# A change to a kernel

A Trainium2 kernel in raw Bass. Each change is traced through the code before it is run; then its result is given, and at the end why.

## The inputs

From the reference program:

~~~python
kernel_name = 'mk_recurrent_d1_jaxref_r8_2fecbe'
_drawn_inputs = setup_inputs
def setup_inputs(seed: int=0):
    np.random.seed(seed)
    _w = jnp.asarray
    def _L0_attn_setup():
        import jax, jax.numpy as jnp
        import numpy as np
        D = 128
        H = 16
        HD = D // H
        EPS = 1e-06
        def rms_norm(x, w):
            xf = x.astype(jnp.float32)
            rms = jnp.sqrt(jnp.mean(xf * xf, axis=-1, keepdims=True) + EPS)
            return (xf / rms * w.astype(jnp.float32)).astype(x.dtype)
        key = jax.random.key(seed)
        ks = jax.random.split(key, 6)
        B, S = (2, 256)
        x = jax.random.normal(ks[0], (B, S, D), dtype=jnp.float32)
        Wqkv = jax.random.normal(ks[1], (3 * D, D), dtype=jnp.float32) * (1.0 / np.sqrt(D))
        bqkv = jax.random.normal(ks[2], (3 * D,), dtype=jnp.float32) * 0.02
        Wproj = jax.random.normal(ks[3], (D, D), dtype=jnp.float32) * (1.0 / np.sqrt(D))
        bproj = jax.random.normal(ks[4], (D,), dtype=jnp.float32) * 0.02
        qn_w = jnp.ones((HD,), dtype=jnp.float32)
        kn_w = jnp.ones((HD,), dtype=jnp.float32)
        return {'x': x, 'Wqkv': Wqkv, 'bqkv': bqkv, 'Wproj': Wproj, 'bproj': bproj, 'qn_w': qn_w, 'kn_w': kn_w}
    _L0_attn_in = _L0_attn_setup()
    def _L0_ffn_setup():
        import jax, jax.numpy as jnp
        import numpy as np
        DIM = 128
        HIDDEN = 384
        SCALE = 1.0 / 127.0
        def _dequant(w_int, dtype):
            return w_int.astype(dtype) * jnp.asarray(SCALE, dtype)
        key = jax.random.key(seed)
        k_x, k_g, k_u, k_d = jax.random.split(key, 4)
        x = jax.random.normal(k_x, (4, 256, DIM), dtype=jnp.float32)
        w_gate = jax.random.randint(k_g, (HIDDEN, DIM), -127, 128, dtype=jnp.int32)
        w_up = jax.random.randint(k_u, (HIDDEN, DIM), -127, 128, dtype=jnp.int32)
        w_down = jax.random.randint(k_d, (DIM, HIDDEN), -127, 128, dtype=jnp.int32)
        return {'x': x, 'w_gate': w_gate, 'w_up': w_up, 'w_down': w_down}
    _L0_ffn_in = _L0_ffn_setup()
    _d = {'L0_attn_x': _L0_attn_in['x'], 'L0_attn_Wqkv': _L0_attn_in['Wqkv'], 'L0_attn_bqkv': _L0_attn_in['bqkv'], 'L0_attn_Wproj': _L0_attn_in['Wproj'], 'L0_attn_bproj': _L0_attn_in['bproj'], 'L0_attn_qn_w': _L0_attn_in['qn_w'], 'L0_attn_kn_w': _L0_attn_in['kn_w'], 'L0_ffn_w_gate': _L0_ffn_in['w_gate'], 'L0_ffn_w_up': _L0_ffn_in['w_up'], 'L0_ffn_w_down': _L0_ffn_in['w_down']}
    _x0 = _d['L0_attn_x']
    _d['L0_attn_x'] = jax.random.normal(jax.random.fold_in(jax.random.key(seed), 1), (4, 1024, 128), dtype=_x0.dtype)
    del _x0
    return _d
def setup_inputs(seed=0):
    import zlib
    import numpy as np
    out = dict(_drawn_inputs(seed))
    spreads = {'L0_attn_qn_w': (1.0, 0.2), 'L0_attn_kn_w': (1.0, 0.2)}
    factors = {}
    for name, (base, spread) in spreads.items():
        noise = np.random.default_rng([zlib.crc32(name.encode()), seed]).standard_normal(out[name].shape)
        drawn = base * np.exp(spread * noise) if base else spread * noise
        out[name] = jnp.asarray(drawn.astype(out[name].dtype))
    for name, factor in factors.items():
        out[name] = (out[name] * factor).astype(out[name].dtype)
    return out
~~~

## The kernel

This version passes the check below. Parts that the changes do not touch are left out, as marked.

~~~python
from contextlib import ExitStack
import concourse.bass as bass
from concourse import mybir
F32 = mybir.dt.float32
BF16 = mybir.dt.bfloat16
I32 = mybir.dt.int32
U32 = mybir.dt.uint32
ALU = mybir.AluOpType
ACT = mybir.ActivationFunctionType
AX_X = mybir.AxisListType.X
AX_XY = mybir.AxisListType.XY
P = 128
D = 128
H = 16
HD = D // H
HIDDEN = 384
HC = HIDDEN // P
B, S = 4, 1024
UNIT = 512
T = UNIT // P
UNITS = B * S // UNIT
QUADS = H // 4
KT = S // P
STEPS = QUADS * KT
GROUPS = 2 * STEPS
PARTS = 3
ROWS = PARTS * PARTS * HD
KROWS = ROWS + PARTS
SRING = 3
PRING = 8
VW = 32
BLOCKS = UNIT // VW
LN_EPS = 1e-5
RMS_EPS = 1e-6
W_SCALE = 1.0 / 127.0
SCORE_SCALE = HD ** -0.5
SAFE_BOUND = 60.0
RSQRT_MAGIC = 1597463007.0
POST_JOBS = [(2, "proj", 0)]
PREP_JOBS = [(3, "xT", 0), (7, "qkv", 0), (8, "qkv", 1), (9, "qkv", 2), (10, "qkv", 3), (19, "kT", 1), (20, "qT", 0)]
FFN_JOBS = [(4, "gate", 0), (5, "gate", 1), (6, "gate", 2), (12, "up", 0), (14, "up", 1), (16, "up", 2),
            (28, "down", 0)]
DOWN_STEPS = {22: 0, 24: 1, 26: 2, 28: 3}
FIRST_JOBS = [(0, "xT", 0)] + [(1 + t, "qkv", t) for t in range(T)] + [(5, "qT", 0), (6, "kT", 1), (7, "down", 0), (8, "down", 1)]
SECOND_JOBS = [(0, "xT", 0)] + [(1 + t, "qkv", t) for t in range(T)] + [(5, "kT", 1), (6, "qT", 0)]
TANH_GATE_GROUP = 16
TANH_Y_GROUP = 60
LATE_TANH_GROUP = 8
LATE_G2_STEP = 6
X_STATS_STEPS = (11, 17, 24)
RMS_STEPS = {12: 0, 13: 1, 14: 2, 15: 3, 16: 4}
class Jobs:
    def __init__(self, jobs, before):
        self.order = [(name, arg) for _, name, arg in sorted(jobs)]
        self.steps = [step for step, _, _ in sorted(jobs)]
        self.before = before
    def free(self, name, arg=0):
        return self.before + self.order.index((name, arg))
    def filled(self, name, arg=0):
        return self.before + self.order.index((name, arg)) + 1
    def at(self, step):
        return [job for job, s in zip(self.order, self.steps) if s == step]
def jobs_of(post, prep, before):
    return Jobs(POST_JOBS * post + (PREP_JOBS + FFN_JOBS) * prep, before)
N_PREP, N_POST, N_FIRST = len(PREP_JOBS), len(POST_JOBS), len(FIRST_JOBS)
N_NEXT = N_PREP + len(FFN_JOBS)
LAST_JOBS = Jobs(POST_JOBS, N_FIRST + (UNITS - 2) * N_NEXT + (UNITS - 1) * N_POST)
def slot_of(g):
    return 1 if g == GROUPS - 1 else g % SRING
def last_user(g):
    slot = slot_of(g)
    return next(k for k in range(g - 1, g - 6, -1) if slot_of(k % GROUPS) == slot)
def attention_ffn(nc, x, WqkvT, bqkv, WprojT, bproj, qn_w, kn_w, w_gateT, w_upT, w_downT, out, force_general=False):
    with ExitStack() as ctx:
        def sb(name, shape, dt=F32):
            return ctx.enter_context(nc.sbuf_tensor(name, shape, dt))
        def sem(name):
            return ctx.enter_context(nc.semaphore(name))
        q_rows = nc.dram_tensor("q_rows", (UNITS, H, HD, PARTS, UNIT), BF16, kind="Internal").ap()
        k_rows = nc.dram_tensor("k_rows", (B, PARTS, HD, H, S), BF16, kind="Internal").ap()
        shifts = nc.dram_tensor("shifts", (UNITS, PARTS, H, UNIT), BF16, kind="Internal").ap()
        scores = ctx.enter_context(nc.psum_tensor("scores", [P, SRING, 2, 512], F32))
        heads_o = ctx.enter_context(nc.psum_tensor("heads_o", [P, UNIT], F32))
        misc = ctx.enter_context(nc.psum_tensor("misc", [P, 512], F32))
# ... lines 85 to 96 left out
        norm_w = sb("norm_w", [P, 2])
# ... lines 98 to 126 left out
        class Workspace:
            def __init__(self, tag, room, bank, n, parts=None):
                self.bank = bank
                self.xn = room(tag + "xn", [P, T, D])
                self.xT = room(tag + "xT", [P, UNIT])
                self.qk = room(tag + "qk", [P, T, 2 * D])
                self.sq = room(tag + "sq", [P, T, 2 * D])
                self.qkn = self.sq
                self.full = room(tag + "full", [P, UNIT])
                self.rest = room(tag + "rest", [P, UNIT])
                self.parts = room(tag + "parts", [P, 2, PARTS, UNIT], BF16) if parts is None else parts
                self.rs_t, self.rs_y = rs_t[:, n, :], rs_y[:, n, :]
        gate = sb("gate", [P, HC, UNIT])
# ... lines 140 to 153 left out
        class Sems:
            def __init__(self, tag, early=0):
                self.early = early
                self.filled = sem(tag + "filled")
                self.free = sem(tag + "free")
                self.xn_ready = sem(tag + "xn_ready")
                self.sq_ready = sem(tag + "sq_ready")
                self.rms_ready = sem(tag + "rms_ready")
                self.qkn_ready = sem(tag + "qkn_ready")
                self.k_split = sem(tag + "k_split")
                self.q_split = sem(tag + "q_split")
                self.k_stored = sem(tag + "k_stored")
                self.q_stored = sem(tag + "q_stored")
        def tile(name, shape, dt=F32):
            return sb(name, shape, dt)[:]
        misc_ap = misc[:]
        first_ws = Workspace("a_", tile, misc_ap, 0)
        second_ws = Workspace("b_", early_room, scores[:, 0, 0, :], 1, second_parts)
        assert early_at[0] <= PRING * 2 * UNIT
        banks = scores[:].rearrange("p a b c -> p (a b) c")
        gate_banks = banks[:, 1:1 + HC, :]
        up_banks = [banks[:, 4, :], banks[:, 5, :], heads_o[:]]
        main = Sems("")
        second = Sems("b_")
        general = Sems("g_", early=1)
        ffn_filled = sem("ffn_filled")
        ffn_free = sem("ffn_free")
        full_ready = sem("full_ready")
        part_ready = sem("part_ready")
        attn_ready = sem("attn_ready")
        norm_loaded = sem("norm_loaded")
        w_loaded = sem("w_loaded")
        ffn_loaded = sem("ffn_loaded")
        x_first = sem("x_first")
        x_rest = sem("x_rest")
        ident_zero = sem("ident_zero")
        ident_ready = sem("ident_ready")
        ring_set = sem("ring_set")
        ones_set = sem("ones_set")
        zeros_set = sem("zeros_set")
        w_ready = sem("w_ready")
        bound_ready = sem("bound_ready")
        shifts_zero = sem("shifts_zero")
# ... lines 197 to 213 left out
        K_STORED = PARTS * 16
        Q_STORED = 16
        W_DMAS = 4
        FFN_DMAS = 5
        HEAD_DMAS = 2 * PARTS
        KQ_DMAS = 2 * PARTS + 1
        ENGINES = 5
        x_v = x.rearrange("b (t p) c -> p (b t) c", p=P)
        out_v = out.rearrange("b (u t p) c -> (b u) p t c", p=P, t=T)
        def need(engine, semaphore, value):
            if not isinstance(value, int) or value > 0:
                engine.wait_ge(semaphore, value)
        block = ctx.enter_context(nc.Block())
        def run_bodies(engine, body):
            before = N_FIRST
            body(0, jobs_of(0, 1, before), post=False, prep=True, first=True)
            before += N_NEXT
            step = N_NEXT + N_POST
            with engine.Fori(0, UNITS - 3) as k:
                body(k + 1, jobs_of(1, 1, k * step + before), post=True, prep=True, first=False)
            before += (UNITS - 3) * step
            with engine.Fori(0, 2) as k:
                body(k + UNITS - 2, jobs_of(1, 0, k * N_POST + before), post=True, prep=False, first=False)
        first_jobs, second_jobs = Jobs(FIRST_JOBS, 0), Jobs(SECOND_JOBS, 0)
        def general_path(engine, run):
            engine.wait_ge(bound_ready, 1)
            flag = engine.value_load(unsafe[0:1, 0:1], min_val=0, max_val=1)
            with engine.If(flag > 0):
                run()
                engine.wait_ge(g_over, ENGINES)
        @block.sync
        def _(sp):
# ... lines 246 to 252 left out
            def store_k(u, p, ws, s):
                sp.wait_ge(s.k_split, p + 1)
                for c in range(PARTS):
                    dst = k_rows[bass.ds(u // 2, 1), c, :, :, bass.ds(u % 2 * UNIT, UNIT)]
                    sp.dma_start(dst.rearrange("b d h s -> h d (b s)"), ws.parts[:, 1, c, :]).then_inc(s.k_stored, 16)
            def store_q(u, p, ws, s):
                sp.wait_ge(s.q_split, p + 1)
                sp.dma_start(q_rows[bass.ds(u, 1)].rearrange("u h d r s -> (u h d) r s"), ws.parts[:, 0, :, :]
                             ).then_inc(s.q_stored, 16)
            def load_q(i, heads, slot, n, done):
                src = q_rows[bass.ds(i, 1), heads, :, :, :].rearrange("u h d r s -> (u d r) h s")
                for c in range(PARTS):
                    sp.dma_start(q_ring[c * PARTS * HD:(c + 1) * PARTS * HD, slot, 0:n, :], src).then_inc(done, 16)
            def load_k(i, heads, slot, n, done):
                src = k_rows[bass.ds(i // 2, 1), :, :, heads, :].rearrange("b c d h s -> (b c d) h s")
                for r in range(PARTS):
                    sp.dma_start(k_ring[r:ROWS:PARTS, slot, 0:n, :], src).then_inc(done, 16)
            def load_shifts(i, q, done):
                sp.dma_start(q_ring[ROWS:KROWS, q, :, :], shifts[bass.ds(i, 1), :, 4 * q:4 * q + 4, :].rearrange(
                    "u a h s -> (u a) h s")).then_inc(done, 16)
            def load_quads(i, quads, first=False):
                for q in quads:
                    if not first:
                        sp.wait_ge(probs_used, (i - 1) * STEPS + KT * (q + 1))
                    heads = slice(4 * q, 4 * q + 4)
                    load_k(i, heads, q, 4, kq_loaded[q])
                    load_q(i, heads, q, 4, kq_loaded[q])
                    load_shifts(i, q, kq_loaded[q])
            def store_out(i):
                sp.wait_ge(out_ready, i + 1)
                sp.dma_start(out_v[bass.ds(i, 1)].rearrange("a p t c -> p (a t) c"), joined_x[:]).then_inc(out_stored, 16)
            sp.wait_ge(shifts_zero, 16)
            def run_general():
                sp.sem_inc(general.k_stored, K_STORED)
                sp.sem_inc(general.q_stored, Q_STORED)
                sp.sem_inc(g_stored, PARTS * 16)
                with sp.Fori(0, UNITS) as u:
                    store_k(u, u, first_ws, general)
                    store_q(u, u, first_ws, general)
                sp.wait_ge(general.k_stored, (UNITS + 1) * K_STORED)
                sp.wait_ge(general.q_stored, (UNITS + 1) * Q_STORED)
                with sp.Fori(0, UNITS) as u:
                    with sp.Fori(0, H) as h:
                        n = u * H + h
                        load_k(u, bass.ds(h, 1), 0, 1, g_loaded)
                        load_q(u, bass.ds(h, 1), 0, 1, g_loaded)
                        sp.wait_ge(g_shift, n + 2)
                        dst = shifts[bass.ds(u, 1), :, bass.ds(h, 1), :].rearrange("u a h (t p) -> p (u a h) t", p=P)
                        for a in range(PARTS):
                            sp.dma_start(dst[:, a, :], shift_parts[:, a, :], allow_slow_non_contiguous=True
                                         ).then_inc(g_stored, 16)
                sp.wait_ge(g_stored, (UNITS * H + 1) * PARTS * 16)
                sp.drain().then_inc(g_over, 1)
# ... lines 306 to 309 left out
            sp.wait_ge(ones_set, 1)
            sp.wait_ge(main.q_stored, Q_STORED)
            load_q(0, slice(0, 4), 0, 4, kq_loaded[0])
            load_shifts(0, 0, kq_loaded[0])
            sp.wait_ge(second.k_stored, K_STORED)
            sp.wait_ge(main.k_stored, K_STORED)
            load_k(0, slice(0, 4), 0, 4, kq_loaded[0])
            load_quads(0, range(1, QUADS), first=True)
            store_q(1, 0, second_ws, second)
            def body(i, jobs, post, prep, first):
                if not first:
                    sp.wait_ge(main.k_stored, (i + 1) * K_STORED if prep else (UNITS - 1) * K_STORED)
                    sp.wait_ge(main.q_stored, i * Q_STORED)
                    load_quads(i, range(QUADS))
                if post:
                    store_out(i - 1)
                if prep:
                    store_k(i + 2, i + 1, first_ws, main)
                    store_q(i + 2, i + 1, first_ws, main)
                if first:
                    sp.wait_ge(second.q_stored, Q_STORED)
            run_bodies(sp, body)
            store_out(UNITS - 1)
            sp.wait_ge(out_stored, (UNITS + 1) * 16)
            sp.wait_ge(main.k_stored, (UNITS - 1) * K_STORED)
            sp.wait_ge(main.q_stored, (UNITS - 1) * Q_STORED)
        @block.gpsimd
        def _(pool):
# ... lines 338 to 347 left out
            pool.wait_ge(ffn_loaded, FFN_DMAS * 16)
            nc.gpsimd.tensor_scalar(w_ffn[:], w_int, W_SCALE, None, ALU.mult).then_inc(w_ready, 1)
            def square(jobs, ws, s):
                pool.wait_ge(s.free, jobs.filled("qkv", T - 1) + s.early)
                nc.gpsimd.tensor_tensor(ws.sq, ws.qk, ws.qk, ALU.mult).then_inc(s.sq_ready, 1)
            def norm(p, ws, s):
                pool.wait_ge(s.rms_ready, p + 1)
                heads = ws.qk.rearrange("p t (h d) -> p (t h) d", d=HD)
                nc.gpsimd.tensor_tensor(ws.qkn.rearrange("p t (h d) -> p (t h) d", d=HD), heads,
                                        ws.rs_y.unsqueeze(2).broadcast_to(heads.shape), ALU.mult
                                        ).then_inc(s.qkn_ready, 1)
            def other_parts(n, m, ws, done):
                pool.wait_ge(part_ready, n + 1)
                nc.gpsimd.tensor_tensor(ws.rest, ws.full, ws.parts[:, m, 0, :], ALU.subtract)
                pool.drain()
                nc.gpsimd.tensor_copy(ws.parts[:, m, 1, :], ws.rest)
                pool.drain()
                nc.gpsimd.tensor_tensor(ws.parts[:, m, 2, :], ws.rest, ws.parts[:, m, 1, :], ALU.subtract
                                        ).then_inc(done, 1)
            def load_v(i, first):
                for q in range(QUADS):
                    if not first:
                        pool.wait_ge(probs_used, (i - 1) * STEPS + KT * (q + 1))
                        pool.sem_inc(v_turns, 1)
                    for t in range(KT):
                        src = v_all[:, bass.ds(i // 2 * KT + t, 1), 4 * q * HD:4 * (q + 1) * HD]
                        move = nc.gpsimd.tensor_copy(v_ring[:, q, t, :, 0:HD],
                                                     src.rearrange("p t (h d) -> p (t h) d", d=HD))
                    move.then_inc(v_loaded[q], 1)
            def run_general():
                with pool.Fori(0, UNITS) as u:
                    square(Jobs(PREP_JOBS, u * N_PREP), first_ws, general)
                    norm(u, first_ws, general)
                pool.drain().then_inc(g_over, 1)
            general_path(pool, run_general)
            pool.wait_ge(ones_set, 1)
            pool.wait_ge(main.free, first_jobs.filled("qkv", T - 1))
            pool.wait_ge(second.free, second_jobs.filled("qkv", T - 1))
            load_v(0, first=True)
            norm(0, first_ws, main)
            norm(0, second_ws, second)
            other_parts(1, 1, second_ws, second.k_split)
            other_parts(3, 0, second_ws, second.q_split)
            def body(i, jobs, post, prep, first):
                if not first:
                    load_v(i, first)
                if prep:
                    square(jobs, first_ws, main)
                    norm(i + 1, first_ws, main)
            run_bodies(pool, body)
        @block.tensor
        def _(pe):
            def transposed(bank, tiles):
                for t, tile in enumerate(tiles):
                    last = nc.tensor.transpose(bank[:, t * P:(t + 1) * P], tile, ident[:])
                return last
            def prep_job(name, arg, p, jobs, ws, s):
                need(pe, s.free, jobs.free(name, arg) + s.early)
                if name == "xT":
                    pe.wait_ge(s.xn_ready, p + 1)
                    last = transposed(ws.bank, [ws.xn[:, t, :] for t in range(T)])
                elif name == "qkv":
                    last = nc.tensor.matmul(ws.bank[:, 0:3 * D], ws.xT[:, arg * P:(arg + 1) * P], wqkv[:],
                                            start=True, stop=True)
                else:
                    pe.wait_ge(s.qkn_ready, p + 1)
                    last = transposed(ws.bank, [ws.qkn[:, t, arg * D:(arg + 1) * D] for t in range(T)])
                last.then_inc(s.filled, 1)
            def ffn_job(name, arg, jobs):
                need(pe, main.free, jobs.free(name, arg))
                w = w_ffn[:, 0 if name == "gate" else 1, arg * P:(arg + 1) * P]
                nc.tensor.matmul(misc_ap, w, first_ws.xT, start=True, stop=True).then_inc(main.filled, 1)
            def down(tiles, jobs, arg=0):
                if tiles[0] == 0:
                    pe.wait_ge(main.free, jobs.free("down", arg))
                for t in tiles:
                    for c in range(HC):
                        last = nc.tensor.matmul(misc[:, t * D:(t + 1) * D], gate[:, c, t * P:(t + 1) * P],
                                                w_ffn[:, 2, c * D:(c + 1) * D], start=c == 0, stop=c == HC - 1)
                if tiles[-1] == T - 1:
                    last.then_inc(main.filled, 1)
            def project(i, jobs):
                need(pe, main.free, jobs.free("proj"))
                pe.wait_ge(attn_ready, i)
                for t in range(T):
                    last = nc.tensor.matmul(misc[:, t * D:(t + 1) * D], attnT[:, t * P:(t + 1) * P], wproj[:],
                                            start=True, stop=True)
                last.then_inc(main.filled, 1)
            pe.wait_ge(ident_ready, 1)
            pe.wait_ge(w_loaded, W_DMAS * 16)
            def run_general():
                with pe.Fori(0, UNITS) as u:
                    jobs = Jobs(PREP_JOBS, u * N_PREP)
                    for name, arg in jobs.order:
                        prep_job(name, arg, u, jobs, first_ws, general)
                with pe.Fori(0, UNITS * H) as n:
                    pe.wait_ge(g_loaded, (n + 1) * (HEAD_DMAS * 16))
                    for t in range(T):
                        if t < 2:
                            pe.wait_ge(g_shift, n + 1)
                        else:
                            pe.wait_ge(g_max, n * T + t - 1)
                        for half in range(2):
                            last = nc.tensor.matmul(scores[:, t % 2, half, :], q_ring[0:ROWS, 0, 0, t * P:(t + 1) * P],
                                                    k_ring[0:ROWS, 0, 0, half * 512:(half + 1) * 512],
                                                    start=True, stop=True)
                        last.then_inc(g_scores, 1)
                pe.drain().then_inc(g_over, 1)
            general_path(pe, run_general)
            def first_job(name, arg):
                prep_job(name, arg, 0, first_jobs, first_ws, main)
            def second_job(name, arg):
                prep_job(name, arg, 0, second_jobs, second_ws, second)
            def early_hidden(unit, which, banks):
                for c in range(HC):
                    last = nc.tensor.matmul(banks[c], w_ffn[:, which, c * P:(c + 1) * P],
                                            (first_ws, second_ws)[unit].xT, start=True, stop=True)
                last.then_inc(ffn_filled, 1)
# ... lines 466 to 468 left out
            for t in range(T):
                first_job("qkv", t)
                second_job("qkv", t)
            pe.wait_ge(w_ready, 1)
            early_hidden(0, 0, gates)
            early_hidden(0, 1, up_banks)
            first_job("qT", 0)
            second_job("kT", 1)
            first_job("kT", 1)
            pe.wait_ge(ffn_free, 1)
            early_hidden(1, 0, gates)
            second_job("qT", 0)
            pe.wait_ge(ffn_free, 2)
            down(range(T), first_jobs)
            early_hidden(1, 1, up_banks)
            pe.wait_ge(ffn_free, 4)
            down(range(T), first_jobs, 1)
            def score_group(g, i, first):
                q, t, pair = g // (2 * KT), g // 2 % KT, g % 2
                if first and g == 0:
                    pe.wait_ge(second.free, N_PREP)
                if g % (2 * KT) == 0:
                    pe.wait_ge(kq_loaded[q], (i + 1) * (KQ_DMAS * 16))
                if not first or last_user(g) >= 0:
                    pe.wait_ge(probs_ready, i * GROUPS + last_user(g) + 1)
                for k in range(2):
                    j = 2 * pair + k
                    last = nc.tensor.matmul(scores[:, slot_of(g), k, :], k_ring[:, q, j, t * P:(t + 1) * P],
                                            q_ring[:, q, j, :], start=True, stop=True)
                last.then_inc(scores_ready, 1)
            def weigh_v(n, i):
                q, t = n // KT, n % KT
                if t == 0:
                    pe.wait_ge(v_loaded[q], i + 1)
                    need(pe, o_free, i * QUADS + q)
                pe.wait_ge(probs_ready, i * GROUPS + 2 * n + 2)
                for j in range(4):
                    last = nc.tensor.matmul(heads_o[j * VW:(j + 1) * VW, :], v_ring[:, q, t, j, :],
                                            probs[:, (2 * n + j // 2) % PRING, j % 2, :],
                                            start=t == 0, stop=t == KT - 1)
                last.then_inc(probs_used, 1)
            def body(i, jobs, post, prep, first):
                score_group(0, i, first)
                for n in range(STEPS):
                    score_group(2 * n + 1, i, first)
                    if not prep and n < STEPS - 1:
                        score_group(2 * n + 2, i, first)
                    if n > 0:
                        weigh_v(n - 1, i)
                    elif post:
                        weigh_v(STEPS - 1, i - 1)
                    if prep and n < STEPS - 1:
                        score_group(2 * n + 2, i, first)
                    for name, arg in jobs.at(n):
                        if (n, name, arg) in PREP_JOBS:
                            prep_job(name, arg, i + 1, jobs, first_ws, main)
                        elif name == "proj":
                            project(i, jobs)
                        elif name != "down":
                            ffn_job(name, arg, jobs)
                    if prep and n in DOWN_STEPS:
                        down([DOWN_STEPS[n]], jobs)
            run_bodies(pe, body)
            weigh_v(STEPS - 1, UNITS - 1)
            project(UNITS, LAST_JOBS)
        @block.scalar
        def _(act):
            act.dma_start(norm_rows[0:1, 0, :], qn_w[0:1, 0:HD]).then_inc(norm_loaded, 16)
            act.dma_start(norm_rows[0:1, 1, :], kn_w[0:1, 0:HD]).then_inc(norm_loaded, 16)
            act.dma_start(wqkv[:], WqkvT).then_inc(w_loaded, 16)
            act.dma_start(bqkv_b[:], bqkv.partition_broadcast(P)).then_inc(w_loaded, 16)
            act.dma_start(norm_w[:, 0:1], qn_w.rearrange("a p -> p a")).then_inc(w_loaded, 16)
            act.dma_start(norm_w[:, 1:2], kn_w.rearrange("a p -> p a")).then_inc(w_loaded, 16)
            act.dma_start(w_int[:, 0, :], w_gateT).then_inc(ffn_loaded, 16)
            act.dma_start(w_int[:, 1, :], w_upT).then_inc(ffn_loaded, 16)
# ... lines 544 to 546 left out
            def run_general():
                act.drain().then_inc(g_over, 1)
            general_path(act, run_general)
            def square(jobs, ws, s):
                act.wait_ge(s.free, jobs.filled("qkv", T - 1))
                nc.scalar.activation(ws.sq, ws.qk, ACT.Square).then_inc(s.sq_ready, 1)
            def early_gate_tanh(unit):
                act.wait_ge(ffn_filled, 2 * unit + 1)
                need(act, ffn_free, 2 * unit)
                nc.scalar.activation(tanh_gate[:], gate_banks, ACT.Tanh, scale=0.5).then_inc(gate_tanh_done, 1)
            def gate_tanh(jobs):
                act.wait_ge(main.free, jobs.filled("gate", HC - 1))
                nc.scalar.activation(tanh_gate[:], gate[:], ACT.Tanh, scale=0.5).then_inc(gate_tanh_done, 1)
            def y_tanh(jobs, arg=0):
                act.wait_ge(main.free, jobs.filled("down", arg))
                nc.scalar.activation(tanh_y[:], y[:], ACT.Tanh, scale=0.5).then_inc(y_tanh_done, 1)
            def first_part(n, m, ws):
                act.wait_ge(full_ready, n + 1)
                nc.scalar.activation(ws.parts[:, m, 0, :], ws.full, ACT.Copy).then_inc(part_ready, 1)
            square(first_jobs, first_ws, main)
            square(second_jobs, second_ws, second)
# ... lines 568 to 572 left out
            y_tanh(first_jobs)
            act.wait_ge(second.q_split, 1)
            def body(i, jobs, post, prep, first):
                for g in range(GROUPS):
                    if g == TANH_GATE_GROUP and prep:
# ... lines 578 to 589 left out
        def _(dve):
            def rsqrt(x_, y_, t_, piece=None):
                if piece in (None, 0):
                    nc.vector.tensor_scalar(t_.bitcast(U32), x_.bitcast(U32), 1, None, ALU.logical_shift_right)
                    dve.drain()
                    last = nc.vector.tensor_scalar(y_.bitcast(I32), t_.bitcast(I32), -1.0, RSQRT_MAGIC,
                                                   ALU.mult, ALU.add)
                    dve.drain()
                for step in (1, 2, 3):
                    if piece in (None, step):
                        nc.vector.scalar_tensor_tensor(t_, y_, -0.5, y_, ALU.mult, ALU.mult)
                        dve.drain()
                        nc.vector.tensor_tensor(t_, t_, x_, ALU.mult)
                        dve.drain()
                        last = nc.vector.scalar_tensor_tensor(y_, t_, 1.5, y_, ALU.add, ALU.mult)
                        dve.drain()
                return last
            def x_sums(tiles):
                for t in tiles:
                    nc.vector.bn_stats(stats[:, t, :], x_all[:, t, :])
                dve.drain()
                for t in tiles:
                    nc.vector.bn_aggr(mv[:, t, :], stats[:, t, :])
                dve.drain()
            def x_rsqrt(tiles):
                n = len(tiles)
                some = slice(tiles[0], tiles[0] + n)
                nc.vector.tensor_scalar(rs_x[:, 0, 0:n], mv[:, some, 1], LN_EPS, None, ALU.add)
                dve.drain()
                rsqrt(rs_x[:, 0, 0:n], ln_r[:, some], rs_t[:, 0, 0:n])
            def norm_x(u, ws, s):
                for t in range(T):
                    tile = bass.ds(u * T + t, 1)
                    last = nc.vector.tensor_scalar(ws.xn[:, t:t + 1, :], x_all[:, tile, :],
                                                   mv[:, tile, 0:1].rearrange("p a b -> p (a b)"), ln_r[:, tile],
                                                   ALU.subtract, ALU.mult)
                last.then_inc(s.xn_ready, 1)
            def sum_squares(p, ws, s):
                dve.wait_ge(s.sq_ready, p + 1)
                nc.vector.tensor_reduce(ws.rs_t, ws.sq.rearrange("p t (h d) -> p (t h) d", d=HD), AX_X, ALU.add)
                dve.drain()
            def rms(piece, p, s):
                x_, y_, t_ = rs_x[:, 0, :], rs_y[:, 0, :], rs_t[:, 0, :]
                if piece == 0:
                    sum_squares(p, first_ws, s)
                elif piece == 1:
                    nc.vector.tensor_scalar(x_, t_, 1.0 / HD, RMS_EPS, ALU.mult, ALU.add)
                    dve.drain()
                    rsqrt(x_, y_, t_, 0)
                else:
                    rsqrt(x_, y_, t_, piece - 1)
                    if piece == 4:
                        nc.vector.engine_nop().then_inc(s.rms_ready, 1)
            def weighted(m, ws):
                return nc.vector.tensor_scalar(ws.full, ws.bank, norm_w[:, m:m + 1], None, ALU.mult)
            def other_parts(m, ws):
                nc.vector.tensor_tensor(ws.rest, ws.full, ws.parts[:, m, 0, :], ALU.subtract)
                dve.drain()
                nc.vector.tensor_copy(ws.parts[:, m, 1, :], ws.rest)
                dve.drain()
                return nc.vector.tensor_tensor(ws.parts[:, m, 2, :], ws.rest, ws.parts[:, m, 1, :], ALU.subtract)
            def split(m, ws, free, done):
                weighted(m, ws).then_inc(free, 1)
                dve.drain()
                nc.vector.tensor_copy(ws.parts[:, m, 0, :], ws.full)
                dve.drain()
                other_parts(m, ws).then_inc(done, 1)
            def prep_job(name, arg, u, p, jobs, ws, s):
                dve.wait_ge(s.filled, jobs.filled(name, arg))
                if name == "xT":
                    nc.vector.tensor_copy(ws.xT, ws.bank).then_inc(s.free, 1)
                elif name == "qkv":
                    nc.vector.tensor_tensor(ws.qk[:, arg, :], ws.bank[:, 0:2 * D], bqkv_b[:, 0:2 * D], ALU.add)
                    nc.vector.tensor_tensor(v_all[:, bass.ds(u * T + arg, 1), :],
                                            ws.bank[:, 2 * D:3 * D].unsqueeze(1),
                                            bqkv_b[:, 2 * D:3 * D].unsqueeze(1), ALU.add).then_inc(s.free, 1)
                elif name == "kT":
                    need(dve, s.k_stored, (p + s.early) * K_STORED)
                    split(arg, ws, s.free, s.k_split)
                else:
                    need(dve, s.q_stored, (p + s.early) * Q_STORED)
                    split(arg, ws, s.free, s.q_split)
            def ffn_job(name, arg, u, jobs):
                dve.wait_ge(main.filled, jobs.filled(name, arg))
                if name == "gate":
                    nc.vector.tensor_copy(gate[:, arg, :], misc_ap).then_inc(main.free, 1)
                elif name == "up":
                    dve.wait_ge(gate_tanh_done, u + 1)
                    nc.vector.scalar_tensor_tensor(tanh_gate[:, arg, :], tanh_gate[:, arg, :], 1.0, gate[:, arg, :],
                                                   ALU.add, ALU.mult)
                    dve.drain()
                    nc.vector.scalar_tensor_tensor(gate[:, arg, :], tanh_gate[:, arg, :], 0.5, misc_ap,
                                                   ALU.mult, ALU.mult).then_inc(main.free, 1)
                else:
                    nc.vector.tensor_copy(y[:], misc_ap).then_inc(main.free, 1)
            def early_gates(unit):
                dve.wait_ge(gate_tanh_done, unit + 1)
                nc.vector.scalar_tensor_tensor(tanh_gate[:], tanh_gate[:], 1.0, gate_banks, ALU.add, ALU.mult
                                               ).then_inc(ffn_free, 1)
                dve.drain()
            def early_ups(unit):
                dve.wait_ge(ffn_filled, 2 * unit + 2)
                for c in range(HC):
                    last = nc.vector.scalar_tensor_tensor(gate[:, c, :], tanh_gate[:, c, :], 0.5, up_banks[c],
                                                          ALU.mult, ALU.mult)
                last.then_inc(ffn_free, 1)
            def gate_of_y(u):
                dve.wait_ge(y_tanh_done, u + 1)
                tiles = [t[:].rearrange("p (t c) -> p t c", t=T) for t in (tanh_y, y)]
                nc.vector.scalar_tensor_tensor(g2_all[:, bass.ds(u * T, T), :], tiles[0], 1.0, tiles[1],
                                               ALU.add, ALU.mult)
                dve.drain()
            def take_heads(q, i):
                dve.wait_ge(probs_used, i * STEPS + KT * (q + 1))
                nc.vector.transpose(heads_t[:].rearrange("p b m -> p (b m)"), heads_o[:]).then_inc(o_free, 1)
                dve.drain()
                nc.vector.reciprocal(denom_r[:], heads_t[:, :, HD])
                dve.drain()
                nc.vector.tensor_tensor(attn[:, :, q * HD:(q + 1) * HD], heads_t[:, :, 0:HD],
                                        denom_r[:].unsqueeze(2).broadcast_to([P, BLOCKS, HD]), ALU.mult)
                dve.drain()
                if q == QUADS - 1:
                    nc.vector.transpose(attnT, attn.rearrange("p b c -> p (b c)")).then_inc(attn_ready, 1)
            def join(i, jobs):
                dve.wait_ge(main.filled, jobs.filled("proj"))
                tiles = bass.ds((i - 1) * T, T)
                joined_t = joined.rearrange("p (t c) -> p t c", t=T)
                nc.vector.tensor_tensor(joined_t, misc[:].rearrange("p (t c) -> p t c", t=T),
                                        bproj_b[:].unsqueeze(1).broadcast_to([P, T, D]), ALU.add
                                        ).then_inc(main.free, 1)
                dve.drain()
                nc.vector.scalar_tensor_tensor(joined_t, joined_t, 0.5, g2_all[:, tiles, :], ALU.mult, ALU.mult)
                dve.drain()
                dve.wait_ge(out_stored, i * 16)
                nc.vector.tensor_tensor(joined_x[:], joined_t, x_all[:, tiles, :], ALU.add).then_inc(out_ready, 1)
            nc.vector.memset(zeros, 0.0).then_inc(zeros_set, 1)
            dve.wait_ge(norm_loaded, 2 * 16)
# ... lines 727 to 731 left out
            nc.vector.tensor_scalar(bound[0:1, HD + 1:HD + 2], bound[0:1, HD:HD + 1],
                                    -1.0 if force_general else SAFE_BOUND / HD ** 0.5, None, ALU.is_le)
            dve.drain()
            nc.vector.tensor_scalar(unsafe[:], bound[0:1, HD + 1:HD + 2], -1.0, 1.0, ALU.mult, ALU.add
                                    ).then_inc(bound_ready, 1)
            dve.wait_ge(x_first, 2 * 16)
            x_sums(range(2 * T))
            x_rsqrt(range(2 * T))
            def run_general():
                dve.wait_ge(w_loaded, W_DMAS * 16)
                nc.vector.engine_nop().then_inc(general.free, 1)
                nc.vector.engine_nop().then_inc(g_shift, 1)
                dve.wait_ge(x_rest, (UNITS - 2) * 16)
                x_sums(range(2 * T, UNITS * T))
                x_rsqrt(range(2 * T, UNITS * T))
                with dve.Fori(0, UNITS) as u:
                    norm_x(u, first_ws, general)
                    jobs = Jobs(PREP_JOBS, u * N_PREP)
                    for name, arg in jobs.order:
                        prep_job(name, arg, u, u, jobs, first_ws, general)
                        if (name, arg) == ("qkv", T - 1):
                            for piece in range(5):
                                rms(piece, u, general)
                with dve.Fori(0, UNITS * H) as n:
                    for t in range(T):
                        dve.wait_ge(g_scores, n * T + t + 1)
                        nc.vector.tensor_reduce(row_max[:, t:t + 1], scores[:, t % 2, :, :], AX_XY, ALU.max
                                                ).then_inc(g_max, 1)
                    dve.drain()
                    dve.wait_ge(g_stored, (n + 1) * (PARTS * 16))
                    nc.vector.tensor_scalar(shift_parts[:, 0, :], row_max[:], -1.0, None, ALU.mult)
                    dve.drain()
                    nc.vector.scalar_tensor_tensor(shift_rest[:], row_max[:], -1.0, shift_parts[:, 0, :],
                                                   ALU.mult, ALU.subtract)
                    dve.drain()
                    nc.vector.tensor_copy(shift_parts[:, 1, :], shift_rest[:])
                    dve.drain()
                    nc.vector.tensor_tensor(shift_parts[:, 2, :], shift_rest[:], shift_parts[:, 1, :],
                                            ALU.subtract).then_inc(g_shift, 1)
                dve.drain().then_inc(g_over, 1)
            general_path(dve, run_general)
            def first_job(name, arg):
                prep_job(name, arg, 0, 0, first_jobs, first_ws, main)
            def second_job(name, arg):
                prep_job(name, arg, 1, 0, second_jobs, second_ws, second)
            def early_weighted(name, m, jobs, ws, s):
                dve.wait_ge(s.filled, jobs.filled(name, m))
                weighted(m, ws).then_inc(s.free, 1)
                dve.drain().then_inc(full_ready, 1)
            def early_parts(n, m, ws, done):
                dve.wait_ge(part_ready, n + 1)
                other_parts(m, ws).then_inc(done, 1)
                dve.drain()
            norm_x(0, first_ws, main)
# ... lines 786 to 797 left out
            nc.vector.engine_nop().then_inc(main.rms_ready, 1)
            nc.vector.engine_nop().then_inc(second.rms_ready, 1)
            early_gates(0)
            early_weighted("qT", 0, first_jobs, first_ws, main)
            early_weighted("kT", 1, second_jobs, second_ws, second)
            early_parts(0, 0, first_ws, main.q_split)
            early_weighted("kT", 1, first_jobs, first_ws, main)
            early_ups(0)
            early_parts(2, 1, first_ws, main.k_split)
            early_gates(1)
            dve.wait_ge(second.k_split, 1)
            early_weighted("qT", 0, second_jobs, second_ws, second)
            ffn_job("down", 0, 0, first_jobs)
            early_ups(1)
            gate_of_y(0)
            ffn_job("down", 1, 1, first_jobs)
            dve.wait_ge(x_rest, (UNITS - 2) * 16)
            x_sums(range(2 * T, 3 * T))
            x_rsqrt(range(2 * T, 3 * T))
            def body(i, jobs, post, prep, first):
                for n in range(STEPS):
                    if n == 0 and prep:
                        norm_x(i + 2, first_ws, main)
                    if n == 0 and post:
                        take_heads(QUADS - 1, i - 1)
                    elif n and n % KT == 0:
                        if n == KT and first:
                            dve.wait_ge(second.k_stored, K_STORED)
                            dve.wait_ge(second.q_stored, Q_STORED)
                        take_heads(n // KT - 1, i)
                    for name, arg in jobs.at(n):
                        if (n, name, arg) in PREP_JOBS:
                            prep_job(name, arg, i + 2, i + 1, jobs, first_ws, main)
                        elif name == "proj":
                            join(i, jobs)
                        else:
                            ffn_job(name, arg, i + 2, jobs)
                    if n in RMS_STEPS and prep:
                        rms(RMS_STEPS[n], i + 1, main)
                    if first and n == LATE_G2_STEP:
                        gate_of_y(1)
                    if first and n in X_STATS_STEPS:
                        half = (UNITS - 3) * T // 2
                        if n == X_STATS_STEPS[0]:
                            x_sums(range(3 * T, 3 * T + half))
                        elif n == X_STATS_STEPS[1]:
                            x_sums(range(3 * T + half, UNITS * T))
                        else:
                            x_rsqrt(range(3 * T, UNITS * T))
                if prep:
                    gate_of_y(i + 2)
            run_bodies(dve, body)
            take_heads(QUADS - 1, UNITS - 1)
            join(UNITS, LAST_JOBS)
def kernel(**inputs):
# ... lines 853 to 856 left out
    laid_out = {
# ... lines 858 to 862 left out
        "qn_w": np.tile(np.asarray(inputs["L0_attn_qn_w"]), H)[None, :],
        "kn_w": np.tile(np.asarray(inputs["L0_attn_kn_w"]), H)[None, :],
# ... lines 865 to 870 left out
    for name, a in laid_out.items():
        a = np.ascontiguousarray(a)
        arrays[f"in_{name}"] = a
        args.append(nc.dram_tensor(f"in_{name}", a.shape, mybir.dt.from_np(a.dtype), kind="ExternalInput").ap())
    out = nc.dram_tensor("out_0", (B, S, D), F32, kind="ExternalOutput").ap()
# ... lines 876 to 879 left out
~~~

## The check

Each version is built for the chip and then run in the instruction-level simulator with its race detector on. The run must end, and the outputs must be finite and agree with the reference within bounds. A version can fail by a data race, a semaphore race, a deadlock, NaN or inf, wrong values, a read of memory that it has not written, or a refusal by the build. The simulator fills memory that was never written with NaN and refuses most reads of bytes that still belong to an earlier tile.

## Change 1, to the kernel above

~~~diff
--- before.py
+++ after.py
@@ -37,12 +37,14 @@
 SAFE_BOUND = 60.0
 RSQRT_MAGIC = 1597463007.0
 POST_JOBS = [(2, "proj", 0)]
-PREP_JOBS = [(3, "xT", 0), (7, "qkv", 0), (8, "qkv", 1), (9, "qkv", 2), (10, "qkv", 3), (19, "kT", 1), (20, "qT", 0)]
+PREP_JOBS = [(7, "qkv", 0), (8, "qkv", 1), (9, "qkv", 2), (10, "qkv", 3)]
 FFN_JOBS = [(4, "gate", 0), (5, "gate", 1), (6, "gate", 2), (12, "up", 0), (14, "up", 1), (16, "up", 2),
-            (28, "down", 0)]
-DOWN_STEPS = {22: 0, 24: 1, 26: 2, 28: 3}
+            (26, "down", 0)]
+DOWN_STEPS = {20: 0, 22: 1, 24: 2, 26: 3}
+X_T_STEP, K_T_STEP, Q_T_STEP = 1, 17, 21
+GENERAL_JOBS = [(0, "xT", 0)] + [(1 + t, "qkv", t) for t in range(T)] + [(5, "kT", 1), (6, "qT", 0)]
 FIRST_JOBS = [(0, "xT", 0)] + [(1 + t, "qkv", t) for t in range(T)] + [(5, "qT", 0), (6, "kT", 1), (7, "down", 0), (8, "down", 1)]
-SECOND_JOBS = [(0, "xT", 0)] + [(1 + t, "qkv", t) for t in range(T)] + [(5, "kT", 1), (6, "qT", 0)]
+SECOND_JOBS = GENERAL_JOBS
 TANH_GATE_GROUP = 16
 TANH_Y_GROUP = 60
 LATE_TANH_GROUP = 8
@@ -62,8 +64,8 @@
         return [job for job, s in zip(self.order, self.steps) if s == step]
 def jobs_of(post, prep, before):
     return Jobs(POST_JOBS * post + (PREP_JOBS + FFN_JOBS) * prep, before)
-N_PREP, N_POST, N_FIRST = len(PREP_JOBS), len(POST_JOBS), len(FIRST_JOBS)
-N_NEXT = N_PREP + len(FFN_JOBS)
+N_GENERAL, N_POST, N_FIRST = len(GENERAL_JOBS), len(POST_JOBS), len(FIRST_JOBS)
+N_NEXT = len(PREP_JOBS) + len(FFN_JOBS)
 LAST_JOBS = Jobs(POST_JOBS, N_FIRST + (UNITS - 2) * N_NEXT + (UNITS - 1) * N_POST)
 def slot_of(g):
     return 1 if g == GROUPS - 1 else g % SRING
@@ -178,6 +180,7 @@
         general = Sems("g_", early=1)
         ffn_filled = sem("ffn_filled")
         ffn_free = sem("ffn_free")
+        xT_ready = sem("xT_ready")
         full_ready = sem("full_ready")
         part_ready = sem("part_ready")
         attn_ready = sem("attn_ready")
@@ -376,7 +379,7 @@
                     move.then_inc(v_loaded[q], 1)
             def run_general():
                 with pool.Fori(0, UNITS) as u:
-                    square(Jobs(PREP_JOBS, u * N_PREP), first_ws, general)
+                    square(Jobs(GENERAL_JOBS, u * N_GENERAL), first_ws, general)
                     norm(u, first_ws, general)
                 pool.drain().then_inc(g_over, 1)
             general_path(pool, run_general)
@@ -413,8 +416,10 @@
                     pe.wait_ge(s.qkn_ready, p + 1)
                     last = transposed(ws.bank, [ws.qkn[:, t, arg * D:(arg + 1) * D] for t in range(T)])
                 last.then_inc(s.filled, 1)
-            def ffn_job(name, arg, jobs):
+            def ffn_job(name, arg, i, jobs):
                 need(pe, main.free, jobs.free(name, arg))
+                if (name, arg) == ("gate", 0):
+                    pe.wait_ge(xT_ready, i + 1)
                 w = w_ffn[:, 0 if name == "gate" else 1, arg * P:(arg + 1) * P]
                 nc.tensor.matmul(misc_ap, w, first_ws.xT, start=True, stop=True).then_inc(main.filled, 1)
             def down(tiles, jobs, arg=0):
@@ -437,7 +442,7 @@
             pe.wait_ge(w_loaded, W_DMAS * 16)
             def run_general():
                 with pe.Fori(0, UNITS) as u:
-                    jobs = Jobs(PREP_JOBS, u * N_PREP)
+                    jobs = Jobs(GENERAL_JOBS, u * N_GENERAL)
                     for name, arg in jobs.order:
                         prep_job(name, arg, u, jobs, first_ws, general)
                 with pe.Fori(0, UNITS * H) as n:
@@ -486,7 +491,7 @@
             def score_group(g, i, first):
                 q, t, pair = g // (2 * KT), g // 2 % KT, g % 2
                 if first and g == 0:
-                    pe.wait_ge(second.free, N_PREP)
+                    pe.wait_ge(second.free, N_GENERAL)
                 if g % (2 * KT) == 0:
                     pe.wait_ge(kq_loaded[q], (i + 1) * (KQ_DMAS * 16))
                 if not first or last_user(g) >= 0:
@@ -525,7 +530,7 @@
                         elif name == "proj":
                             project(i, jobs)
                         elif name != "down":
-                            ffn_job(name, arg, jobs)
+                            ffn_job(name, arg, i, jobs)
                     if prep and n in DOWN_STEPS:
                         down([DOWN_STEPS[n]], jobs)
             run_bodies(pe, body)
@@ -640,6 +645,26 @@
                     rsqrt(x_, y_, t_, piece - 1)
                     if piece == 4:
                         nc.vector.engine_nop().then_inc(s.rms_ready, 1)
+            def transposed(out, tiles):
+                for a in range(0, P, VW):
+                    for b in range(0, P, VW):
+                        nc.vector.transpose(out.rearrange("p (t s) -> p t s", t=T)[b:b + VW, :, a:a + VW],
+                                            tiles[a:a + VW, :, b:b + VW])
+            def transposed_x():
+                transposed(first_ws.xT, first_ws.xn)
+                dve.drain().then_inc(xT_ready, 1)
+            def transposed_split(m, p, stored, done):
+                ws = first_ws
+                dve.wait_ge(main.qkn_ready, p + 1)
+                transposed(ws.rest, ws.qkn[:, :, m * D:(m + 1) * D])
+                dve.drain()
+                nc.vector.tensor_scalar(ws.full, ws.rest, norm_w[:, m:m + 1], None, ALU.mult)
+                dve.drain()
+                dve.wait_ge(*stored)
+                nc.vector.tensor_copy(ws.parts[:, m, 0, :], ws.full)
+                dve.drain()
+                other_parts(m, ws).then_inc(done, 1)
+                dve.drain()
             def weighted(m, ws):
                 return nc.vector.tensor_scalar(ws.full, ws.bank, norm_w[:, m:m + 1], None, ALU.mult)
             def other_parts(m, ws):
@@ -746,7 +771,7 @@
                 x_rsqrt(range(2 * T, UNITS * T))
                 with dve.Fori(0, UNITS) as u:
                     norm_x(u, first_ws, general)
-                    jobs = Jobs(PREP_JOBS, u * N_PREP)
+                    jobs = Jobs(GENERAL_JOBS, u * N_GENERAL)
                     for name, arg in jobs.order:
                         prep_job(name, arg, u, u, jobs, first_ws, general)
                         if (name, arg) == ("qkv", T - 1):
@@ -818,6 +843,7 @@
                 for n in range(STEPS):
                     if n == 0 and prep:
                         norm_x(i + 2, first_ws, main)
+                        dve.drain()
                     if n == 0 and post:
                         take_heads(QUADS - 1, i - 1)
                     elif n and n % KT == 0:
@@ -832,6 +858,12 @@
                             join(i, jobs)
                         else:
                             ffn_job(name, arg, i + 2, jobs)
+                    if prep and n == X_T_STEP:
+                        transposed_x()
+                    elif prep and n == K_T_STEP:
+                        transposed_split(1, i + 1, (main.k_stored, (i + 1) * K_STORED), main.k_split)
+                    elif prep and n == Q_T_STEP:
+                        transposed_split(0, i + 1, (main.q_stored, (i + 1) * Q_STORED), main.q_split)
                     if n in RMS_STEPS and prep:
                         rms(RMS_STEPS[n], i + 1, main)
                     if first and n == LATE_G2_STEP:
~~~

### Trace

1. The hunks, in order.
 - Constants: `PREP_JOBS` keeps only the four "qkv" jobs. "down" moves to step 26, with `DOWN_STEPS` at 20/22/24/26. New: `X_T_STEP, K_T_STEP, Q_T_STEP = 1, 17, 21` and `GENERAL_JOBS`, to which `SECOND_JOBS` now equals.
 - Counts: `N_PREP` becomes `N_GENERAL`, and `N_NEXT = len(PREP_JOBS) + len(FFN_JOBS)`.
 - New semaphore `xT_ready`.
 - Pool, PE and DVE general paths use `GENERAL_JOBS`.
 - PE `ffn_job` takes `i`, and "gate" 0 waits on `xT_ready`. `score_group` waits on `N_GENERAL`.
 - DVE gains `transposed`, `transposed_x` and `transposed_split`, touching `xn`, `xT`, `qkn` (= `sq`), `rest`, `full`, `parts`.
 - DVE `body`: a drain after `norm_x`, and three calls at steps 1, 17 and 21.

2. Job counts. `GENERAL_JOBS` has 1+4+2 = 7 entries. `second.free` gets 1 (xT) + 4 (qkv) + 2 (weighted) = 7, so `pe.wait_ge(second.free, N_GENERAL)` is met exactly. `N_FIRST` = 9, `N_NEXT` = 4+7 = 11, `N_POST` = 1. With UNITS = 8: body 0 covers 9 to 20, five trips of 12 reach 80, two trips of 1 reach 82. `LAST_JOBS` starts at 9 + 6*11 + 7 = 82. The counts agree.

3. Job order within one steady body: proj(2), gate(4,5,6), qkv(7..10), up(12,14,16), down(26). PE and DVE walk the same sorted list with `jobs.at(n)`. In body 0 gate 0 needs `main.free` >= 9, which is the `N_FIRST` total after the two early downs. The last is down, free index 9+10 = 19, filled 20. Each job increments `filled` once and `free` once. The transposes no longer touch `misc`, `filled` or `free`, and no entry for them remains. This bookkeeping closes.

4. Who else used the removed jobs' waits? The old "xT" job waited `xn_ready` on PE, and PE wrote `misc`; the DVE copied to `xT` and incremented `free`. Now `norm_x` writes `xn`, `dve.drain()` follows, and `transposed_x` reads it on the same engine. The Trainium skill's Vector page says a same-engine read after write needs more than queue order; the explicit drain supplies it here. `main.xn_ready` is still incremented but no wait in a steady body depends on it.

5. Can PE read `xT` early? DVE: `dve.drain().then_inc(xT_ready, 1)` after 16 transposes. PE: `pe.wait_ge(xT_ready, i + 1)` before gate 0. Body 0 waits 1 after one increment; body 3 waits 4; body 5 waits 6. Only prep bodies 0..5 increment or wait. qkv at step 7 and ups at 12 onward come behind gate 0 in PE's order. No other increment can reach the value sooner.

6. Does step 1 overwrite an `xT` still being read? The last steady reader is up 2 at step 16; DVE waits `main.filled` for it in `ffn_job` before using `misc`. Matmuls complete in order, so all earlier readers are done. In body 0 the earlier readers are first qkv and `early_hidden(0, ...)`; `early_ups(0)` waits `ffn_filled` 2, reached by the last matmul of `early_hidden(0, 1, ...)`. Overwriting `xn` at step 0 is also ordered: in body 0 DVE had waited on the early xT fill; later the reader is DVE itself, drained.

7. Are the block indices right? For a = 32, b = 64: input `xn[32:64, t, 64:96]`, output `xT` partitions 64..95, columns t*128 + 32..63. That gives xT[d, t*128+s] = xn[s, t, d], which is what PE produced. Each call carries shape [32, 4, 32] on both sides, 128 elements per partition, that is four 32-wide runs. For q, m = 0 takes `qkn` columns 0..127; for k, m = 1 takes 128..255. All 16 (a, b) pairs fill the 128 x 512 output, so no byte stays unwritten.

8. Are the operands legal? The transpose was used on fp32 before, on 2-D views with 128 partitions. New are 3-D views, quadrant starts 0/32/64/96, and an output quadrant that differs from the input one. The skill describes a DVE transpose as independent 32 x 32 blocks from SBUF to SBUF; each operand starts on a quadrant and its later dims step along the partition. Does the differing quadrant meet the hang rule? That rule needs two SBUF tensor inputs in different quadrants, and a transpose has one. Whether the builder accepts a 3-D pattern in `transpose` is not settled by any printed line; this is a residual risk.

9. Is `qkn` ready at step 17? `rms` piece 4 runs on DVE at step 16 and increments `rms_ready`. Pool `norm` waits p + 1 and increments `qkn_ready`; DVE waits `main.qkn_ready, p + 1` with p = i + 1, so 2 in body 0 (1 came from the early norm). Pool's earlier work, `load_v` and `square`, depends on `probs_used` up to i*32 and on qkv 3, both before step 17. No cycle forms.

10. Does Pool overwrite `sq` while DVE still reads it? `square` in the next body waits `main.free` for qkv 3, incremented by DVE after step 21 of the previous body and after its drains. `qk` is rewritten at steps 7..10 of the next body, after DVE has seen `qkn_ready`, so Pool's read of it is over. The same wait covers `rs_y`.

11. `transposed_split`: `rest` is written, drained, read into `full`, drained, then `parts[:, m, 0, :]` and `other_parts`, which rewrites `rest`. Drains separate each pair, and the last call ends in a drain. In body 0 ACT's read of `full` is over: `early_parts(0/2)` waited `part_ready`. Pool's parts work is on `second_ws`.

12. Store order: `(main.k_stored, (i + 1) * K_STORED)`; body 0 waits 48, set by the early store; body 3 waits 192, after stores of early and bodies 0..2. `k_split` reaches i + 2 and SP waits `store_k(i + 2, i + 1)`, value i + 2. q is alike at 16 per store. The next store cannot begin before this split, so the wait has only one meaning.

13. Down at 20..26: it waits up 2's free, which follows the final write of `gate`. `misc` is idle between. DVE's step 26 waits PE step 26; PE's `weigh_v(24)` at step 25 needs `o_free`, given at DVE step 24. ACT's `y_tanh` at group 60 comes after. No loop of waits appears.

14. `attn`, `attnT` and `joined` are defined in lines left out. Writing `xT` at step 1 now precedes proj and `join` at step 2, so an alias with `xT` would matter; nothing printed shows one.

15. Forecast: no fault follows from the printed lines. The riskiest new access is PE's read of `xT`, closed by `pe.wait_ge(xT_ready, i + 1)` against the drained increment. The remaining doubts are the builder's acceptance of the 3-D transposes and unseen aliases. A pass is expected.

Verdict before the run: it passes the check (chance of passing: 75 in 100).

### Result

The version passed the check.

## Why change 1 passed

A near version failed with a data race:

~~~text
RaceCondition: Single-core race (core 0)
WRITE(a_rest) without proper synchronization with prior op READ(a_rest) which is DVE instruction #358, but this WRITE is only synchronized with DVE instructions through #357.
Prior Instruction I-4704 : DVE TensorTensor out=[dt.bfloat16@a_parts_set+2560:[[3072, 128], [1, 512]]] in=[dt.float32@a_rest_set:[[512, 128], [1, 512]], dt.bfloat16@a_parts_set+2048:[[3072, 128], [1, 512]]] op=AluOpType.subtract  update:S[k_split]++1
Current Instruction I-4706 : DVE StreamTranspose wait:S[qkn_ready]>=R[DVE_tmp_4430] out=[dt.float32@a_rest_set:[[512, 32], [128, 4], [1, 32]]] in=[dt.float32@a_sq_set:[[1024, 32], [256, 4], [1, 32]]] 
~~~

From that version to this one:

~~~diff
--- before.py
+++ after.py
@@ -665,4 +665,5 @@
                 dve.drain()
                 other_parts(m, ws).then_inc(done, 1)
+                dve.drain()
             def weighted(m, ws):
                 return nc.vector.tensor_scalar(ws.full, ws.bank, norm_w[:, m:m + 1], None, ALU.mult)
~~~

It could most easily break where two `transposed_split` calls share `ws.rest` on DVE. The k call runs at `K_T_STEP` 17 and the q call at `Q_T_STEP` 21. In a loop body, the printed DVE code has no job, `rms` piece or `take_heads` between them: jobs end at 16 and resume at 26, `rms` ends at 16, and heads come at 16 and 24.

The k call ends in `other_parts`, whose last instruction reads `ws.rest` and writes `ws.parts[:, m, 2, :]`. The q call then begins with `transposed(ws.rest, ...)`, which overwrites it. What orders them is the closing `dve.drain()` after `other_parts(m, ws).then_inc(done, 1)`.

The near version differs only in lacking that drain. Its message names the pair: I-4704, the TensorTensor reading `a_rest` and updating `k_split`, and I-4706, the StreamTranspose writing `a_rest`. Offset 2560 is `parts[:, 1, 2, :]` (1536 + 1024), so the reader is the k split. The wait on `qkn_ready` between them orders the Pool's norm, not DVE's own earlier read.

The rule comes from the message: a DVE write needs synchronization with an earlier DVE read of the same bytes. What a chip does without the drain was not run.

The trace in hindsight. The forecast was right. Step 11 decided it: it noted that `other_parts` works on `rest` and that "the last call ends in a drain", which is the line the near version lacks. It did not spell out that the k and q calls are neighbours on DVE. Step 15 ranked PE's read of `xT` as the riskiest access, while the near failure was on `rest`.



The result settles step 8's doubt: the build accepts the 3-D transposes. It also shows that step 14's possible alias causes no failure in the check. Step 6's early xT fill, step 12's early store, step 13's place of `y_tanh` and step 14's aliases rested on left-out lines.

To carry over. When a helper that reuses one scratch buffer is called twice on the same engine, check that the first call's last read is drained or waited for before the second call's first write, not only the pairs inside one call.
